# A change to a kernel

A Trainium2 kernel in Tile for eight cores. Each change is traced through the code before it is run; then its result is given, and at the end why.

## The inputs

From the reference program:

~~~python
kernel_name = 'mk_sandwich_d1_jaxref_r4_2a57c9'
_drawn_inputs = setup_float32
def setup_float32(seed: int=0):
    np.random.seed(seed)
    _w = jnp.asarray
    def _L0_attn_setup():
        import math
        import jax, jax.numpy as jnp
        import numpy as np
        NUM_HEAD = 16
        BLOCK_SIZE = 512
        def get_slopes(n):
            def pow2(n):
                start = 2 ** (-2 ** (-(math.log2(n) - 3)))
                return [start * start ** i for i in range(n)]
            if math.log2(n).is_integer():
                return pow2(n)
            c = 2 ** math.floor(math.log2(n))
            return pow2(c) + get_slopes(2 * c)[0::2][:n - c]
        key = jax.random.key(0)
        ks = jax.random.split(key, 5)
        B, T, C = (4, 512, 256)
        x = jax.random.normal(ks[0], (B, T, C), dtype=jnp.float32)
        Wq = 0.02 * jax.random.normal(ks[1], (C, C), dtype=jnp.float32)
        Wk = 0.02 * jax.random.normal(ks[2], (C, C), dtype=jnp.float32)
        Wv = 0.02 * jax.random.normal(ks[3], (C, C), dtype=jnp.float32)
        Wo = 0.02 * jax.random.normal(ks[4], (C, C), dtype=jnp.float32)
        return {'x': x, 'Wq': Wq, 'Wk': Wk, 'Wv': Wv, 'Wo': Wo}
    _L0_attn_in = _L0_attn_setup()
    def _L0_ffn_setup():
        import jax, jax.numpy as jnp
        import numpy as np
        B, S, H, I, E, TOP_K = (1, 512, 256, 512, 8, 2)
        key = jax.random.key(0)
        ks = jax.random.split(key, 6)
        x = jax.random.normal(ks[0], (B, S, H), dtype=jnp.float32)
        Wr = jax.random.normal(ks[1], (H, E), dtype=jnp.float32) * (1.0 / np.sqrt(H))
        br = jnp.zeros((E,), dtype=jnp.float32)
        W1 = jax.random.normal(ks[2], (E, H, I), dtype=jnp.float32) * (1.0 / np.sqrt(H))
        W3 = jax.random.normal(ks[3], (E, H, I), dtype=jnp.float32) * (1.0 / np.sqrt(H))
        W2 = jax.random.normal(ks[4], (E, I, H), dtype=jnp.float32) * (1.0 / np.sqrt(I))
        return {'x': x, 'Wr': Wr, 'br': br, 'W1': W1, 'W3': W3, 'W2': W2}
    _L0_ffn_in = _L0_ffn_setup()
    _d = {'L0_attn_x': _L0_attn_in['x'], 'L0_attn_Wq': _L0_attn_in['Wq'], 'L0_attn_Wk': _L0_attn_in['Wk'], 'L0_attn_Wv': _L0_attn_in['Wv'], 'L0_attn_Wo': _L0_attn_in['Wo'], 'L0_ffn_Wr': _L0_ffn_in['Wr'], 'L0_ffn_br': _L0_ffn_in['br'], 'L0_ffn_W1': _L0_ffn_in['W1'], 'L0_ffn_W3': _L0_ffn_in['W3'], 'L0_ffn_W2': _L0_ffn_in['W2']}
    _x0 = _d['L0_attn_x']
    _d['L0_attn_x'] = jax.random.normal(jax.random.fold_in(jax.random.key(0), 1), (1, 4096, 256), dtype=_x0.dtype)
    del _x0
    return _d
def setup_float32(seed=0):
    import zlib
    import numpy as np
    out = dict(_drawn_inputs(seed))
    spreads = {'L0_ffn_br': (0.0, 0.1)}
    factors = {}
    for name, (base, spread) in spreads.items():
        noise = np.random.default_rng([zlib.crc32(name.encode()), seed]).standard_normal(out[name].shape)
        drawn = base * np.exp(spread * noise) if base else spread * noise
        out[name] = jnp.asarray(drawn.astype(out[name].dtype))
    for name, factor in factors.items():
        out[name] = (out[name] * factor).astype(out[name].dtype)
    return out
def setup_inputs():
    return {k: jnp.asarray(v).astype(jnp.bfloat16) for k, v in setup_float32(0).items()}
~~~

## The kernel

This version passes the check below.

~~~python
import math
import ml_dtypes
import numpy as np
import concourse.bass as bass
from concourse import mybir
F32 = mybir.dt.float32
F16 = mybir.dt.float16
BF16 = mybir.dt.bfloat16
U32 = mybir.dt.uint32
ALU = mybir.AluOpType
ACTF = mybir.ActivationFunctionType
AX = mybir.AxisListType
NH, HD, T, C, E, I = 16, 16, 4096, 256, 8, 512
NQ = T // 8
SLOPES = [2.0 ** (-0.5 * (h + 1)) for h in range(NH)]
VS = 1.0 / 16.0
BMAX = 2.0
WIN = 2 * BMAX + 12.0
VG = 4 * 4 * (HD + 1)
VF = VG + 8
CF = C + 8
ORDER = (1, 3, 2, 0)
WAFTER = 6
BUDGET = 1
KR = 28
def input_shard_spec():
    return {}
def _pieces(v):
    out = []
    v = np.asarray(v, np.float64)
    for _ in range(3):
        p = v.astype(np.float32).astype(ml_dtypes.bfloat16)
        out.append(p)
        v = v - p.astype(np.float64)
    return out
def _tables():
    j = np.arange(T)
    jl = j % 64
    jh = j - jl
    kb = np.ones((12, T), ml_dtypes.bfloat16)
    for i in range(3):
        kb[3 + 2 * i] = jh
        kb[4 + 2 * i] = jl
    qb = np.zeros((4, 9, 4, NQ), ml_dtypes.bfloat16)
    t = np.arange(NQ)
    for g in range(4):
        for hq in range(4):
            s = SLOPES[4 * g + hq]
            for i, p in enumerate(_pieces(-s * 8 * t)):
                qb[hq, i, g] = p
            for i, p in enumerate(_pieces(s)):
                qb[hq, 3 + 2 * i, g] = p
                qb[hq, 4 + 2 * i, g] = p
    mask = np.zeros((8, 128, 128), ml_dtypes.bfloat16)
    sel = np.zeros((128, 16), ml_dtypes.bfloat16)
    p = np.arange(128)
    for hq in range(4):
        for u in range(16):
            sel[32 * hq + u, u] = 1
            for c in range(8):
                mask[c, 32 * hq + u] = np.where(p > 8 * u + c, -1e30, 0.0)
    cen = np.eye(C) - 1.0 / C
    blk = np.zeros((128, 32), ml_dtypes.bfloat16)
    for hq in range(4):
        blk[32 * hq : 32 * hq + 32, 8 * hq : 8 * hq + 8] = 1
    far = (np.arange(1024)[None, :] - 8 * p[:, None]).astype(np.float16)
    return kb, qb, mask, sel, cen.astype(ml_dtypes.bfloat16), blk, far
def _pieces_of(a, h, windowed):
    n = NQ
    if windowed:
        n = 16 + math.ceil(WIN / SLOPES[h] / 8)
    bins, cur, used = [], [], 0
    for kc in range(8 * a + 8):
        q0 = max(0, 16 * kc - 128 * a)
        q1 = min(128, 16 * kc + n - 128 * a)
        while q1 > q0:
            room = 512 - used
            if room == 0 or (kc >= 8 * a and q0 == 16 * kc - 128 * a and room < 16):
                bins.append((h, cur, used))
                cur, used = [], 0
                continue
            w = min(room, q1 - q0)
            cur.append((kc, q0, q0 + w, used))
            used += w
            q0 += w
    bins.append((h, cur, used))
    return bins
def _slots(a, windowed):
    slots, rest = [], []
    def width(todo, h):
        return (-len(todo[h]), -todo[h][0][2], h)
    for g in (3, 2, 1, 0):
        todo = {h: _pieces_of(a, h, windowed) for h in range(4 * g, 4 * g + 4)}
        used = []
        while True:
            left = sorted((h for h in todo if todo[h]), key=lambda h: width(todo, h))
            if len(left) < 2:
                break
            fresh = [h for h in left if h not in used]
            two = fresh[:2] if len(fresh) >= 2 else left[:2]
            slots.append([todo[h].pop(0) for h in two])
            used = two if len(fresh) >= 2 and not used else []
        for h in todo:
            rest += todo[h]
    while rest:
        one = rest.pop(0)
        other = next((o for o in rest if o[0] % 4 != one[0] % 4), None)
        if other is not None:
            rest.remove(other)
        slots.append([one] + ([other] if other else []))
    return slots
def _runs(starts):
    out, i = [], 0
    while i < len(starts):
        if i + 1 == len(starts):
            out.append((starts[i], 16, 1))
            break
        step, k = starts[i + 1] - starts[i], 2
        while i + k < len(starts) and starts[i + k] - starts[i + k - 1] == step:
            k += 1
        out.append((starts[i], step, k))
        i += k
    return out
def kernel(tc, ins, outs):
    nc = tc.nc
    x, wq, wk, wv, wo = (ins["L0_attn_" + n] for n in ("x", "Wq", "Wk", "Wv", "Wo"))
    wr, br, w1, w3, w2 = (ins["L0_ffn_" + n] for n in ("Wr", "br", "W1", "W3", "W2"))
    out = outs[0]
    groups = [list(range(8))]
    kb_np, qb_np, mask_np, sel_np, cen_np, blk_np, far_np = _tables()
    kb_d = nc.inline_tensor(kb_np, name="kbias")
    qb_d = nc.inline_tensor(qb_np, name="qbias")
    mask_d = nc.inline_tensor(mask_np, name="cmask")
    sel_d = nc.inline_tensor(sel_np, name="csel")
    cen_d = nc.inline_tensor(cen_np, name="ccen")
    blk_d = nc.inline_tensor(blk_np, name="cblk")
    far_d = nc.inline_tensor(far_np, name="cfar")
    idb_d = nc.inline_tensor(np.eye(128).astype(ml_dtypes.bfloat16), name="idb")
    id16_d = nc.inline_tensor(np.eye(128, dtype=np.float16), name="id16")
    id32_d = nc.inline_tensor(np.eye(128, dtype=np.float32), name="id32")
    iota_d = nc.inline_tensor(np.tile(np.arange(8, dtype=np.float32), (128, 1)), name="iota8")
    core_d = nc.inline_tensor(np.broadcast_to(np.arange(8, dtype=np.float32)[:, None, None], (8, 128, 1)).copy(), name="corec")
    pid = nc.sync.partition_id()
    from contextlib import ExitStack
    with ExitStack() as st:
        st.enter_context(tc.manual_schedule(engines={mybir.EngineType.PE, mybir.EngineType.Activation, mybir.EngineType.DVE}))
        cst = st.enter_context(tc.sbuf_pool(name="cst", bufs=1))
        wkp = st.enter_context(tc.sbuf_pool(name="wkp", bufs=3))
        pp = st.enter_context(tc.sbuf_pool(name="pp", bufs=6))
        early = ExitStack()
        stp = early.enter_context(tc.sbuf_pool(name="stp", bufs=1))
        sps = st.enter_context(tc.psum_pool(name="sps", bufs=2))
        ops = st.enter_context(tc.psum_pool(name="ops", bufs=1))
        gps = st.enter_context(tc.psum_pool(name="gps", bufs=2))
        def misc(shape, dt):
            return gps.tile(shape, dt, name="gu", tag="gu")
        xf = x[:, :, :].rearrange("o t d -> (o t) d")
        xk = stp.tile([128, 4, C], BF16, name="xk")
        xq = cst.tile([128, 4, C], BF16, name="xq")
        nc.sync.dma_start(
            out=xk[:], in_=xf.rearrange("(r i p) d -> r p i d", r=8, i=4)[bass.ds(pid, 1)].rearrange("o p i d -> (o p) i d")
        )
        wk_s = stp.tile([128, 2, C], BF16, name="wk_s")
        wv_s = stp.tile([128, 2, C], BF16, name="wv_s")
        wq_s = stp.tile([128, 2, C], BF16, name="wq_s")
        wo_s = cst.tile([128, 2, C], BF16, name="wo_s")
        cen = stp.tile([128, 2, C], BF16, name="cen")
        idb = cst.tile([128, 128], BF16, name="idbs")
        id16 = cst.tile([128, 128], F16, name="id16s")
        id32 = cst.tile([128, 128], F32, name="id32s")
        nc.scalar.dma_start(out=wk_s[:], in_=wk[:, :].rearrange("(k p) m -> p k m", p=128))
        nc.scalar.dma_start(out=cen[:], in_=cen_d[:, :].rearrange("(k p) m -> p k m", p=128))
        nc.scalar.dma_start(out=idb[:], in_=idb_d[:, :])
        nc.gpsimd.dma_start(out=wq_s[:], in_=wq[:, :].rearrange("(k p) m -> p k m", p=128))
        nc.gpsimd.dma_start(out=wv_s[:], in_=wv[:, :].rearrange("(k p) m -> p k m", p=128))
        nc.sync.dma_start(
            out=xq[:], in_=xf.rearrange("(a p r) d -> r p a d", a=4, p=128)[bass.ds(pid, 1)].rearrange("o p a d -> (o p) a d")
        )
        blk = stp.tile([128, 32], BF16, name="blk")
        warm = cst.tile([1, 8], F32, name="warm")
        nc.vector.memset(warm[:], 0.0)
        nc.scalar.activation(warm[:], warm[:], ACTF.Exp)
        kall = cst.tile([128, 4, T], BF16, name="kall")
        vall = cst.tile([128, 4, 8, VF], F16, name="vall")
        qb = stp.tile([128, 4, NQ], BF16, name="qb")
        mhalf = cst.tile([128, 8], F32, name="mhalf")
        nc.gpsimd.memset(mhalf[:], -0.5)
        nc.gpsimd.memset(qb[:], 0.0)
        for hq in range(4):
            nc.sync.dma_start(out=kall[32 * hq + 16 : 32 * hq + 28, 3, :], in_=kb_d[:, :])
        for hq in range(4):
            nc.sync.dma_start(out=qb[32 * hq + 16 : 32 * hq + 25, :, :], in_=qb_d[hq])
        sel = cst.tile([128, 16], BF16, name="sel")
        nc.sync.dma_start(out=sel[:], in_=sel_d[:, :])
        mask = cst.tile([128, 128], BF16, name="mask")
        nc.sync.dma_start(out=mask[:], in_=mask_d[bass.ds(pid, 1), :, :].rearrange("o p u -> (o p) u"))
        core = cst.tile([128, 1], F32, name="core")
        nc.sync.dma_start(out=core[:], in_=core_d[bass.ds(pid, 1), :, :].rearrange("o p u -> (o p) u"))
        nc.sync.dma_start(out=blk[:], in_=blk_d[:, :])
        for g in (2, 1, 0):
            for hq in range(4):
                nc.sync.dma_start(out=kall[32 * hq + 16 : 32 * hq + 28, g, :], in_=kb_d[:, :])
        nc.sync.dma_start(out=wo_s[:], in_=wo[:, :].rearrange("(k p) m -> p k m", p=128))
        nc.sync.dma_start(out=id32[:], in_=id32_d[:, :])
        nc.sync.dma_start(out=id16[:], in_=id16_d[:, :])
        iota8 = cst.tile([128, 8], F32, name="iota8s")
        nc.sync.dma_start(out=iota8[:], in_=iota_d[:, :])
        wr_s = cst.tile([128, 2, E], BF16, name="wr_s")
        nc.sync.dma_start(out=wr_s[:], in_=wr[:, :].rearrange("(k p) m -> p k m", p=128))
        br_s = cst.tile([128, E], BF16, name="br_s")
        nc.sync.dma_start(out=br_s[:], in_=br.rearrange("(o e) -> o e", o=1).to_broadcast([128, E]))
        w1_s = cst.tile([128, E, 2, I], BF16, name="w1_s")
        w3_s = cst.tile([128, E, 2, I], BF16, name="w3_s")
        w2_s = cst.tile([128, E, 4, C], BF16, name="w2_s")
        one16 = cst.tile([1, 512], F16, name="one16")
        ones1 = cst.tile([128, 1], F16, name="ones1")
        wkp_s = stp.tile([128, 2, NH, 32], F16, name="wkp_s")
        wqp_s = stp.tile([128, 2, NH, 32], F16, name="wqp_s")
        wvp_s = stp.tile([128, 2, C], F16, name="wvp_s")
        nc.vector.memset(wkp_s[:], 0.0)
        nc.vector.memset(wqp_s[:], 0.0)
        nc.vector.memset(one16[:], 0.0)
        nc.vector.memset(ones1[:], 1.0)
        vloc = stp.tile([128, 4, VF], F16, name="vloc")
        nc.gpsimd.memset(vloc[:], 1.0)
        vl4 = vloc[:, :, 0:VG].rearrange("p g (i h d) -> p g i h d", i=4, h=4)
        va = vall[:, :, :, 0:VG].rearrange("p g r (i h d) -> p g r i h d", i=4, h=4)
        def centred(w, dst, padded):
            ps = sps.tile([128, 2, 512], F32, name="sp", tag="sp")
            for mb in range(2):
                for k in range(2):
                    nc.tensor.matmul(ps[:, mb, 0:C], lhsT=cen[:, k, 128 * mb : 128 * mb + 128], rhs=w[:, k, :], start=k == 0, stop=k == 1)
            if padded:
                nc.scalar.mul(dst[:, :, :, 0:HD], ps[:, :, 0:C].rearrange("p k (h d) -> p k h d", h=NH), 16.0)
            else:
                nc.scalar.mul(dst[:], ps[:, :, 0:C], 16.0)
        def rstd(mv, eps, name, n=1):
            ve = wkp.tile([128, n], F32, name="ve", tag="ve")
            nc.vector.tensor_scalar_add(ve[:], mv[:, :, 1], eps)
            r = wkp.tile([128, n], F32, name="rs", tag="rs")
            nc.gpsimd.tensor_tensor(r[:], ve[:], mhalf[:, 0:n], ALU.pow)
            return r
        def turn(xt, name):
            xT = stp.tile([128, 2, NQ], BF16, name="xT" + name)
            for k in range(2):
                tp = misc([128, NQ], BF16)
                for i in range(4):
                    nc.tensor.transpose(tp[:, 128 * i : 128 * i + 128], xt[:, i, 128 * k : 128 * k + 128], idb[:])
                nc.scalar.copy(xT[:, k, :], tp[:])
            return xT
        def stats(xt, mv):
            s6 = wkp.tile([128, 4, 6], F32, name="s64", tag="s64")
            for i in range(4):
                nc.vector.bn_stats(s6[:, i, :], xt[:, i, :])
            for i in range(4):
                nc.vector.bn_aggr(mv[:, i, :], s6[:, i, :])
        def halves(r, name):
            hl = wkp.tile([128, 2, 4], BF16, name="hl" + name)
            nc.vector.tensor_copy(hl[:, 0, :], r[:])
            nc.vector.tensor_tensor(hl[:, 1, :], r[:], hl[:, 0, :], ALU.subtract)
            return hl
        def along(hl, rb):
            for i in range(4):
                for u in range(2):
                    nc.tensor.matmul(
                        rb[:, 128 * i : 128 * i + 128], lhsT=hl[:, u, i : i + 1].to_broadcast([128, 128]), rhs=idb[:],
                        start=u == 0, stop=u == 1,
                    )
        def proj_mm(w, xT, g, ps):
            for k in range(2):
                nc.tensor.matmul(ps, lhsT=w[:, k, 4 * g : 4 * g + 4, :], rhs=xT[:, k, :], start=k == 0, stop=k == 1)
        def scale(dst, ps, sc, rb):
            nc.vector.scalar_tensor_tensor(dst, ps, sc, rb[:], ALU.mult, ALU.mult)
        def norm2(sq, g, ps):
            nc.tensor.matmul(ps[32 * g : 32 * g + 32, :], lhsT=blk[:], rhs=sq[:], start=True, stop=True, tile_position=(0, 32 * g))
        kloc = stp.tile([128, 4, NQ], BF16, name="kloc")
        qraw = stp.tile([128, 4, NQ], BF16, name="qraw")
        qh = cst.tile([128, 4, NQ], BF16, name="qh")
        mvk = wkp.tile([128, 4, 2], F32, name="mvk")
        mvq = wkp.tile([128, 4, 2], F32, name="mvq")
        heat = misc([128, 512], F32)
        for _ in range(4):
            nc.tensor.matmul(
                heat[:], lhsT=wkp_s[:, 0, 0:4, :], rhs=wkp_s[:, 0].rearrange("p h r -> p (h r)"), start=True, stop=True
            )
        centred(wk_s, wkp_s, True)
        xkT = turn(xk, "k")
        stats(xk, mvk)
        rk = rstd(mvk, 1e-5, "k", 4)
        k3 = ops.tile([128, NQ], F32, name="k3ps", tag="o")
        proj_mm(wkp_s, xkT, 3, k3[:])
        centred(wq_s, wqp_s, True)
        k3s = stp.tile([128, NQ], F32, name="raw", tag="raw")
        nc.scalar.copy(k3s[:], k3[:])
        xqT = turn(xq, "q")
        stats(xq, mvq)
        ka = sps.tile([128, 2, 512], F32, name="sp", tag="sp")
        proj_mm(wkp_s, xkT, 2, ka[:, 0, :])
        hlk = halves(rk, "k")
        rv = wkp.tile([128, 4], F32, name="rv")
        nc.vector.tensor_scalar_mul(rv[:], rk[:], VS / 16)
        rbk = ops.tile([128, NQ], F32, name="rbk", tag="y")
        along(hlk, rbk)
        rq = rstd(mvq, 1e-5, "q", 4)
        scale(kloc[:, 3, :], k3s[:], 1 / 16, rbk)
        centred(wv_s, wvp_s, False)
        q3 = ops.tile([128, NQ], F32, name="q3ps", tag="o")
        proj_mm(wqp_s, xqT, 3, q3[:])
        hlq = halves(rq, "q")
        q3s = stp.tile([128, NQ], F32, name="raw", tag="raw")
        nc.scalar.copy(q3s[:], q3[:])
        rbq = misc([128, NQ], F32)
        along(hlq, rbq)
        rbks = stp.tile([128, NQ], F32, name="rbks")
        nc.scalar.copy(rbks[:], rbk[:])
        proj_mm(wkp_s, xkT, 1, ka[:, 1, :])
        scale(qraw[:, 3, :], q3s[:], 1 / 64, rbq)
        nc.vector.tensor_tensor(qh[:, 3, :], qraw[:, 3, :], qb[:, 3, :], ALU.add)
        scale(kloc[:, 2, :], ka[:, 0, :], 1 / 16, rbks)
        vps = []
        for i2 in range(2):
            if i2 == 0:
                ps = misc([128, 2, C], F32)[:]
            else:
                ps = sps.tile([128, 2, 512], F32, name="sp", tag="sp")[:, 0, :].rearrange("p (b c) -> p b c", b=2)
            for b in range(2):
                for k in range(2):
                    nc.tensor.matmul(
                        ps[:, b, :], lhsT=xkT[:, k, 128 * (2 * i2 + b) : 128 * (2 * i2 + b) + 128], rhs=wvp_s[:, k, :],
                        start=k == 0, stop=k == 1,
                    )
            vps.append(ps)
        rbqs = stp.tile([128, NQ], F32, name="rbqs")
        for i in range(4):
            src = vps[i // 2][:, i % 2, :].rearrange("p (g h d) -> p g h d", g=4, h=4)
            nc.scalar.mul(vl4[:, :, i, :, 0:HD], src, rv[:, i : i + 1])
        nc.scalar.copy(rbqs[:], rbq[:])
        k0 = ops.tile([128, NQ], F32, name="k0ps", tag="o")
        proj_mm(wkp_s, xkT, 0, k0[:])
        q2 = ops.tile([128, NQ], F32, name="q2ps", tag="y")
        proj_mm(wqp_s, xqT, 2, q2[:])
        q1 = misc([128, NQ], F32)
        proj_mm(wqp_s, xqT, 1, q1[:])
        q0 = misc([128, NQ], F32)
        proj_mm(wqp_s, xqT, 0, q0[:])
        scale(kloc[:, 1, :], ka[:, 1, :], 1 / 16, rbks)
        scale(kloc[:, 0, :], k0[:], 1 / 16, rbks)
        for g, ps in ((2, q2), (1, q1), (0, q0)):
            scale(qraw[:, g, :], ps[:], 1 / 64, rbqs)
            nc.vector.tensor_tensor(qh[:, g, :], qraw[:, g, :], qb[:, g, :], ALU.add)
        def largest(src, eng, ps):
            sqs = []
            for g in (3, 2, 1, 0):
                sq = stp.tile([128, NQ], BF16, name="sq", tag="sq", bufs=4)
                eng.tensor_tensor(sq[:], src[:, g, :], src[:, g, :], ALU.mult)
                sqs.append((g, sq))
            for g, sq in sqs:
                yield None
                norm2(sq, g, ps)
            mx = wkp.tile([128, 1], F32, name="n2mx")
            nc.vector.reduce_max(mx[:], ps[:], axis=AX.X)
            yield mx
        def key_norms():
            for kmx in largest(kloc, nc.vector, ops.tile([128, NQ], F32, name="nk", tag="y")):
                yield
            nc.vector.tensor_scalar_min(vloc[:, 0, VG : VG + 1], kmx[:], 60000.0)
        steps = [(a, slot) for a in ORDER for slot in _slots(a, True)]
        sc, ex = {}, {}
        def open_o():
            o_ps = ops.tile([128, 4, 128], F32, name="o_ps", tag="o")
            nc.tensor.matmul(o_ps[:].rearrange("p g q -> p (g q)"), lhsT=one16[0:1, 0:128], rhs=one16[:], start=True, stop=False, skip_group_check=True)
            return o_ps
        def scores(a, slots):
            outs, work = [], []
            for i, slot in enumerate(slots):
                s_ps = sps.tile([128, 2, 512], F32, name="sp", tag="sp")
                mine = []
                for b, (h, cur, used) in enumerate(slot):
                    for n, (kc, q0, q1, off) in enumerate(cur):
                        mine.append((n, b, 32 * (h % 4), h // 4, kc, q0, q1, off))
                outs.append((s_ps, mine))
                work += [(w[0], i, w[1], w[2:], s_ps) for w in mine]
            for n, i, b, (r, g, kc, q0, q1, off), s_ps in sorted(work, key=lambda w: w[:3]):
                nc.tensor.matmul(
                    s_ps[:, b, off : off + q1 - q0],
                    lhsT=kall[r : r + KR, g, 128 * kc : 128 * kc + 128],
                    rhs=qh[r : r + KR, g, 128 * a + q0 : 128 * a + q1],
                    start=n == 0, stop=False, skip_group_check=True,
                )
            late = []
            for i, slot in enumerate(slots):
                for b, (h, cur, used) in enumerate(slot):
                    runs = _runs([off for kc, q0, _, off in cur if q0 == 16 * kc - 128 * a])
                    late += [(n, i, b, 32 * (h % 4), run) for n, run in enumerate(runs)]
            for n, i, b, r, (s0, step, cnt) in sorted(late):
                v = outs[i][0][:, b, s0 : s0 + 16]
                m = sel[r : r + 32, :]
                if cnt > 1:
                    v = bass.AP(v.tensor, v.offset, [list(v.ap[0]), [step, cnt], [1, 16]])
                    m = m.unsqueeze(1).to_broadcast([32, cnt, 16])
                nc.tensor.matmul(v, lhsT=mask[r : r + 32, :], rhs=m, start=False, stop=False, skip_group_check=True)
            return outs
        def expo(slot, s_ps):
            p_sb = pp.tile([128, 2, 512], F16, name="p_sb", tag="p")
            useds = [bn[2] for bn in slot]
            lo = min(useds)
            first = nc.scalar.activation(p_sb[:, 0 : len(slot), 0:lo], s_ps[:, 0 : len(slot), 0:lo], ACTF.Exp)
            for b, u in enumerate(useds):
                if u > lo:
                    nc.scalar.activation(p_sb[:, b, lo:u], s_ps[:, b, lo:u], ACTF.Exp)
            return p_sb, first
        def weigh(o_ps, todo):
            jobs = sorted(((w[0], i, w[1], w, p_sb) for i, (work, p_sb) in enumerate(todo) for w in work), key=lambda j: j[:3])
            jobs = [j[3:] for j in jobs]
            for (n, b, r, g, kc, q0, q1, off), p_sb in jobs:
                nc.tensor.matmul(
                    o_ps[r : r + HD + 1, g, q0:q1],
                    lhsT=va[:, g, kc // 4, kc % 4, r // 32, :],
                    rhs=p_sb[:, b, off : off + q1 - q0],
                    start=False, stop=False, skip_group_check=True, tile_position=(0, r),
                )
        flag = cst.tile([128, 1], F32, name="flag")
        def check_bound():
            for qmx in largest(qraw, nc.gpsimd, misc([128, NQ], F32)):
                yield
            kmx = wkp.tile([128, 1], F32, name="kmxa")
            nc.vector.reduce_max(kmx[:], vall[:, 0, :, VG : VG + 1].rearrange("p r o -> p (r o)"), axis=AX.X)
            nc.vector.tensor_tensor(qmx[:], qmx[:], kmx[:], ALU.mult)
            over = wkp.tile([128, 1], F16, name="over")
            nc.vector.tensor_scalar(over[:], qmx[:], BMAX * BMAX * 0.97, None, ALU.is_gt)
            for _ in range(3):
                yield
            fl = misc([128, 1], F32)
            nc.tensor.matmul(fl[:], lhsT=over[:].to_broadcast([128, 128]), rhs=ones1[:], start=True, stop=True)
            nc.vector.tensor_copy(flag[:], fl[:])
            early.close()
            late = st.enter_context(tc.sbuf_pool(name="late", bufs=1))
            hold["first"] = late.tile([128, 8, CF], BF16, name="first")
            hold["gath"] = late.tile([128, 3, 8, C], BF16, name="gath")
        def load_experts(after):
            first = None
            for e in range(E):
                for d, w, k in ((w1_s, w1, "(k p) i -> p k i"), (w3_s, w3, "(k p) i -> p k i"), (w2_s, w2, "(k p) i -> p k i")):
                    one = nc.sync.dma_start(out=d[:, e], in_=w[e, :, :].rearrange(k, p=128))
                    if first is None:
                        first = one
                        tc.add_manual_dep(
                            one.ins, after.ins.name,
                            mybir.DependencyInfo(mybir.DependencyClass.Sync, mybir.DependencyReason.DATA),
                            reason="the expert weights follow the keys and values",
                        )
        x1s, x2ts, cws = {}, {}, {}
        hold = {}
        def row_max(a):
            far = wkp.tile([128, 1024], F16, name="far", bufs=1)
            nc.sync.dma_start(out=far[:], in_=far_d[:, :])
            farm = wkp.tile([128, 1024], BF16, name="farm", bufs=1)
            nc.vector.tensor_scalar(farm[:], far[:], core[:], -1e30, ALU.is_gt, ALU.mult)
            m = wkp.tile([128, NH], F32, name="rmx")
            for h in range(NH):
                r, g = 32 * (h % 4), h // 4
                mj = wkp.tile([128, 8], F32, name="mj")
                for j in range(a + 1):
                    ps = sps.tile([128, 2, 512], F32, name="sp", tag="sp")
                    for b in range(2):
                        k0 = 1024 * j + 512 * b
                        nc.tensor.matmul(
                            ps[:, b, :], lhsT=qh[r : r + KR, g, 128 * a : 128 * a + 128], rhs=kall[r : r + KR, g, k0 : k0 + 512],
                            start=True, stop=True,
                        )
                    for b in range(2):
                        pf = ps[:, b, :]
                        if j == a:
                            sm = wkp.tile([128, 512], F32, name="smk", bufs=1)
                            nc.vector.tensor_tensor(sm[:], pf, farm[:, 512 * b : 512 * b + 512], ALU.add)
                            pf = sm[:]
                        nc.vector.reduce_max(mj[:, 2 * j + b : 2 * j + b + 1], pf, axis=AX.X)
                nc.vector.reduce_max(m[:, h : h + 1], mj[:, 0 : 2 * a + 2], axis=AX.X)
            mp = wkp.tile([128, NH, 32], BF16, name="mp")
            nc.vector.memset(mp[:], 0.0)
            nc.vector.tensor_scalar_mul(m[:], m[:], -1.0)
            for i in range(3):
                nc.vector.tensor_copy(mp[:, :, 25 + i], m[:])
                if i < 2:
                    nc.vector.tensor_tensor(m[:], m[:], mp[:, :, 25 + i], ALU.subtract)
            tp = misc([128, 4, 128], BF16)
            for g in range(4):
                nc.tensor.transpose(tp[:, g, :], mp[:, 4 * g : 4 * g + 4, :].rearrange("p h r -> p (h r)"), idb[:])
            nc.vector.tensor_tensor(qh[:, :, 128 * a : 128 * a + 128], qh[:, :, 128 * a : 128 * a + 128], tp[:], ALU.add)
        def post(a, o_ps):
            o_sb = wkp.tile([128, 4, 128], F32, name="o_sb", bufs=2)
            nc.vector.tensor_copy(o_sb[:], o_ps[:])
            yield
            yield
            t_ps = misc([128, 4, 128], F32)
            for g in range(4):
                nc.tensor.transpose(t_ps[:, g, :], o_sb[:, g, :], id32[:])
            tv = t_ps[:].rearrange("p g (h r) -> p (g h) r", h=4)
            rl = wkp.tile([128, NH, 1], F32, name="rl")
            nc.vector.reciprocal(rl[:], tv[:, :, HD : HD + 1])
            on = wkp.tile([128, NH, HD], F16, name="on")
            nc.vector.tensor_tensor(on[:], tv[:, :, 0:HD], rl[:].to_broadcast([128, NH, HD]), ALU.mult)
            for _ in range(2):
                yield
            t2 = misc([128, 2, 128], F16)
            onf = on[:].rearrange("p h d -> p (h d)")
            for k in range(2):
                nc.tensor.transpose(t2[:, k, :], onf[:, 128 * k : 128 * k + 128], id16[:])
            onT = wkp.tile([128, 2, 128], F16, name="onT")
            nc.vector.tensor_copy(onT[:], t2[:])
            yield
            a_ps = misc([128, C], F32)
            for k in range(2):
                nc.tensor.matmul(a_ps[:], lhsT=onT[:, k, :], rhs=wo_s[:, k, :], start=k == 0, stop=k == 1)
            at = wkp.tile([128, C], F32, name="at", bufs=1)
            nc.scalar.copy(at[:], a_ps[:])
            s6 = wkp.tile([128, 6], F32, name="s6", tag="s6")
            nc.vector.bn_stats(s6[:], at[:])
            mv = wkp.tile([128, 1, 2], F32, name="mvp")
            nc.vector.bn_aggr(mv[:, 0, :], s6[:])
            r = rstd(mv, 1e-5 * VS * VS, "a")
            yield
            yield
            x1 = wkp.tile([128, C], F32, name="x1", bufs=4)
            nc.vector.tensor_scalar(x1[:], at[:], mv[:, 0, 0:1], r[:], ALU.subtract, ALU.mult)
            nc.vector.tensor_tensor(x1[:], x1[:], xq[:, a, :], ALU.add)
            x1s[a] = x1
            s6 = wkp.tile([128, 6], F32, name="s6", tag="s6")
            nc.vector.bn_stats(s6[:], x1[:])
            mv = wkp.tile([128, 1, 2], F32, name="mvp")
            nc.vector.bn_aggr(mv[:, 0, :], s6[:])
            r = rstd(mv, 1e-5, "b")
            yield
            yield
            xh = wkp.tile([128, C], F16, name="xh2", bufs=2)
            nc.vector.tensor_scalar(xh[:], x1[:], mv[:, 0, 0:1], r[:], ALU.subtract, ALU.mult)
            yield
            t3 = misc([128, 2, 128], F16)
            for k in range(2):
                nc.tensor.transpose(t3[:, k, :], xh[:, 128 * k : 128 * k + 128], id16[:])
            x2t = wkp.tile([128, 2, 128], F16, name="x2t")
            nc.vector.tensor_copy(x2t[:], t3[:])
            x2ts[a] = x2t
            ready.extend((a, e, half) for e in range(E) for half in range(2))
            yield
            l_ps = misc([128, E], F32)
            for k in range(2):
                nc.tensor.matmul(l_ps[:], lhsT=x2t[:, k, :], rhs=wr_s[:, k, :], start=k == 0, stop=k == 1)
            lg = wkp.tile([128, E], F32, name="lg")
            nc.vector.tensor_tensor(lg[:], l_ps[:], br_s[:], ALU.add)
            mx = wkp.tile([128, 8], F32, name="mx")
            ix = wkp.tile([128, 8], U32, name="ix")
            nc.vector.max(mx[:], lg[:])
            nc.vector.max_index(ix[:], mx[:], lg[:])
            ixf = wkp.tile([128, 2], F32, name="ixf")
            nc.vector.tensor_copy(ixf[:], ix[:, 0:2])
            th = wkp.tile([128, 1], F32, name="th")
            df = wkp.tile([128, 1], F32, name="df")
            nc.vector.tensor_tensor(df[:], mx[:, 0:1], mx[:, 1:2], ALU.subtract)
            yield
            nc.scalar.activation(th[:], df[:], ACTF.Tanh, scale=0.5)
            yield
            wgt = wkp.tile([128, 2], F32, name="wgt")
            nc.vector.tensor_scalar(wgt[:, 0:1], th[:], 0.5, 0.5, ALU.mult, ALU.add)
            nc.vector.tensor_scalar(wgt[:, 1:2], th[:], -0.5, 0.5, ALU.mult, ALU.add)
            c1 = wkp.tile([128, E], F32, name="c1")
            nc.vector.tensor_scalar(c1[:], iota8[:], ixf[:, 0:1], wgt[:, 0:1], ALU.is_equal, ALU.mult)
            c2 = wkp.tile([128, E], F32, name="c2")
            nc.vector.tensor_scalar(c2[:], iota8[:], ixf[:, 1:2], wgt[:, 1:2], ALU.is_equal, ALU.mult)
            cw = wkp.tile([128, E], F32, name="cw")
            nc.vector.tensor_tensor(cw[:], c1[:], c2[:], ALU.add)
            cws[a] = cw
        pipe = {"h": None, "y": []}
        ys, accs = {}, {}
        def gate_up(a, e, half, wide):
            gu = (sps.tile([128, 2, 2, 128], F32, name="sp", tag="sp") if wide else misc([128, 2, 2, 128], F32))
            src = x2ts[a]
            for v, w in ((0, w1_s), (1, w3_s)):
                for j in range(2):
                    ic = 2 * half + j
                    for k in range(2):
                        nc.tensor.matmul(gu[:, v, j, :], lhsT=w[:, e, k, 128 * ic : 128 * ic + 128], rhs=src[:, k, :], start=k == 0, stop=k == 1)
            return gu
        def gating(gu, late):
            th = wkp.tile([128, 2, 128], F32, name="tht")
            hh = wkp.tile([128, 2, 128], BF16, name="hht", bufs=4)
            if late:
                nc.scalar.activation(th[:], gu[:, 0], ACTF.Silu)
                nc.vector.scalar_tensor_tensor(hh[:], th[:], 2.0, gu[:, 1], ALU.mult, ALU.mult)
                return hh
            nc.scalar.activation(th[:], gu[:, 0], ACTF.Tanh, scale=0.5)
            gg = wkp.tile([128, 2, 128], F32, name="ggt")
            nc.vector.scalar_tensor_tensor(gg[:], th[:], 1.0, gu[:, 0], ALU.add, ALU.mult)
            nc.vector.tensor_tensor(hh[:], gg[:], gu[:, 1], ALU.mult)
            return hh
        def second(a, e, half, hh, late):
            if half == 0:
                ys[a] = ops.tile([128, C], F32, name="y_ps", tag="o" if late and e % 2 else "y")
            for j in range(2):
                ic = 2 * half + j
                nc.tensor.matmul(ys[a][:], lhsT=hh[:, j, :], rhs=w2_s[:, e, ic, :], start=ic == 0, stop=ic == 3)
            if half == 0:
                return
            while a not in cws:
                beside(1)
            c = cws[a][:, e : e + 1]
            if e == 0:
                accs[a] = wkp.tile([128, C], F32, name="acc", bufs=2)
                nc.scalar.mul(accs[a][:], ys[a][:], c)
            elif late and not posts:
                nc.vector.scalar_tensor_tensor(accs[a][:], ys[a][:], c, accs[a][:], ALU.mult, ALU.add)
            else:
                yc = wkp.tile([128, C], F32, name="yc", bufs=2)
                nc.scalar.mul(yc[:], ys[a][:], c)
                nc.gpsimd.tensor_tensor(accs[a][:], accs[a][:], yc[:], ALU.add)
            if e == E - 1:
                dones.append(done(a, accs[a]))
                background()
        def unit(u, wide=False, late=False):
            gate(late)
            if len(pipe["y"]) > (2 if u is not None else 0):
                one, hh = pipe["y"].pop(0)
                second(*one, hh, late)
            pipe["h"] = (u, gate_up(*u, wide)) if u is not None else None
        def gate(late=False):
            h, pipe["h"] = pipe["h"], None
            if h is not None:
                pipe["y"].append((h[0], gating(h[1], late)))
        def drain(late=False):
            while pipe["h"] is not None or pipe["y"]:
                unit(None, late=late)
            while dones:
                background()
        def done(a, yt):
            yield
            s6 = wkp.tile([128, 6], F32, name="s6", tag="s6")
            nc.vector.bn_stats(s6[:], yt[:])
            mv = wkp.tile([128, 1, 2], F32, name="mvp")
            nc.vector.bn_aggr(mv[:, 0, :], s6[:])
            r = rstd(mv, 4e-5, "c")
            nc.vector.tensor_scalar_sub(yt[:], yt[:], mv[:, 0, 0:1])
            yield
            yield
            ob = wkp.tile([128, CF], BF16, name="ob")
            nc.vector.scalar_tensor_tensor(ob[:, 0:C], yt[:], r[:], x1s[a][:], ALU.mult, ALU.add)
            if a == ORDER[0]:
                nc.vector.tensor_copy(ob[:, C:CF], flag[:].to_broadcast([128, CF - C]))
            obs[a] = ob
        dones = []
        def background():
            for gen in list(dones):
                if next(gen, "end") == "end":
                    dones.remove(gen)
        obs = {}
        def send(a):
            n = CF if a == ORDER[0] else C
            to = hold["first" if a == ORDER[0] else "gath"]
            to = to[:] if a == ORDER[0] else to[:, ORDER.index(a) - 1]
            with tc.collective(replica_groups=groups, shared_outs=[to], sems=1) as cc:
                (rs,) = cc.sems
                inc = cc.remote_dma_broadcast_einops(to, obs[a][:, 0:n], remote_sem=rs, repeat="R p f -> S p R f")
                cc.wait_inc(rs, inc, acquire=[to])
            nc.sync.dma_start(out=out[:, :, :].rearrange("o (a p r) d -> a p (o r) d", a=4, p=128)[a], in_=to[:, :, 0:C])
        order = ORDER
        last = {a: max(n for n, st_ in enumerate(steps) if st_[0] == a) for a in order}
        ready, posts, sent = [], [], []
        o_of, pend = {}, []
        def beside(count):
            for _ in range(count):
                if posts:
                    pa, gen = posts[0]
                    if next(gen, "end") == "end":
                        posts.pop(0)
                background()
            for d in list(obs):
                if d not in sent and not posts:
                    send(d)
                    sent.append(d)
        def fill(n):
            if ready and n >= 0:
                unit(ready.pop(0))
        def exp_of(n):
            if n < len(steps) and n not in ex:
                ex[n] = expo(steps[n][1], sc[n][0])
        def score(ns):
            ns = [n for n in ns if n < len(steps) and n not in sc]
            tiles = sorted({steps[n][0] for n in ns}, key=order.index)
            for a in tiles:
                mine = [n for n in ns if steps[n][0] == a]
                for n, o in zip(mine, scores(a, [steps[n][1] for n in mine])):
                    sc[n] = o
        def turn_of(n):
            a = steps[n][0]
            two = bool(ready) and n + 1 <= last[a]
            took = [n, n + 1] if two else [n]
            for m in took:
                exp_of(m)
            gate()
            score([took[-1] + 1, took[-1] + 2] if two else [n + 1, n + 2])
            if not two:
                exp_of(n + 1)
            if n == WAFTER:
                load_experts(ex[n][1])
            if a not in o_of:
                o_of[a] = open_o()
            pend.extend((sc[m][1], ex[m][0]) for m in took)
            if len(pend) >= 2 or took[-1] == last[a]:
                weigh(o_of[a], pend)
                pend.clear()
            if took[-1] == last[a]:
                posts.append((a, post(a, o_of[a])))
            for m in took:
                if n >= 4:
                    beside(1)
                if two:
                    gate()
                    exp_of(m + 2)
                fill(m)
            return took[-1] + 1
        kslots = kall[:].rearrange("p g (r t) -> p g r t", r=8)
        kparts = {(g, hq): kslots[32 * hq : 32 * hq + 16, g] for g in range(4) for hq in range(4)}
        with tc.collective(
            replica_groups=groups, shared_outs=[*kparts.values(), *(vall[:, g] for g in range(4))], sems=8
        ) as cc:
            tot = {}
            def send_k(g):
                tot[g] = 0
                for hq in range(4):
                    tot[g] += cc.remote_dma_broadcast_einops(
                        kparts[g, hq], kloc[32 * hq : 32 * hq + 16, g], remote_sem=cc.sems[g], repeat="R p t -> S p R t"
                    )
            def send_v(g):
                tot[4 + g] = cc.remote_dma_broadcast_einops(
                    vall[:, g], vloc[:, g], remote_sem=cc.sems[4 + g], repeat="R p f -> S p R f"
                )
            def wait_k(g):
                cc.wait_inc(cc.sems[g], tot[g], acquire=[kparts[g, hq] for hq in range(4)])
            def wait_v(g):
                cc.wait_inc(cc.sems[4 + g], tot[4 + g], acquire=[vall[:, g]])
            send_k(3)
            send_v(3)
            send_k(2)
            wait_k(3)
            for n in (0, 1):
                sc[n] = scores(steps[n][0], [steps[n][1]])[0]
            ex[0] = expo(steps[0][1], sc[0][0])
            send_k(1)
            send_v(2)
            wait_k(2)
            wait_v(3)
            send_k(0)
            send_v(1)
            norms = key_norms()
            n = 0
            while n < 5:
                n = turn_of(n)
                next(norms, None)
            for _ in norms:
                pass
            wait_v(2)
            send_v(0)
            for g in (1, 0):
                wait_k(g)
                wait_v(g)
        dones.append(check_bound())
        while n < len(steps):
            n = turn_of(n)
        wide = False
        while posts or ready:
            late = True
            beside(1)
            for _ in range(1):
                if ready:
                    wide = not wide
                    unit(ready.pop(0), wide, late)
        drain(True)
        for d in obs:
            if d not in sent:
                send(d)
        anyf = wkp.tile([1, 1], F32, name="anyf")
        nc.vector.reduce_max(anyf[:], hold["first"][0:1, :, C], axis=AX.X)
        anyi = cst.tile([1, 1], mybir.dt.int32, name="anyi")
        nc.vector.tensor_copy(anyi[:], anyf[:])
        redo = nc.values_load(anyi[0:1, 0:1], min_val=0, max_val=128)
        with tc.If(redo > 0):
            cws.clear()
            for a in range(4):
                row_max(a)
                o_ps = open_o()
                for slot in _slots(a, False):
                    s_ps, work = scores(a, [slot])[0]
                    weigh(o_ps, [(work, expo(slot, s_ps)[0])])
                for _ in post(a, o_ps):
                    pass
                ready.clear()
                for e in range(E):
                    for half in range(2):
                        unit((a, e, half))
                drain()
                send(a)
~~~

## The check

Each version is built for the chip and then run in the instruction-level simulator with its race detector on. The run must end, and the outputs must be finite and agree with the reference within bounds. A version can fail by a data race, a semaphore race, a deadlock, NaN or inf, wrong values, a read of memory that it has not written, or a refusal by the build. The simulator fills memory that was never written with NaN and refuses most reads of bytes that still belong to an earlier tile. Tile gives a tile its slot at its first write; tiles of one tag take their slots in the order in which the code first writes them, while other ready work may be reordered; a deadlock over slots is found when the kernel is built.

## Change 1, to the kernel above

~~~diff
--- before.py
+++ after.py
@@ -488,13 +488,13 @@
                 nc.tensor.transpose(tp[:, g, :], mp[:, 4 * g : 4 * g + 4, :].rearrange("p h r -> p (h r)"), idb[:])
             nc.vector.tensor_tensor(qh[:, :, 128 * a : 128 * a + 128], qh[:, :, 128 * a : 128 * a + 128], tp[:], ALU.add)
         def post(a, o_ps):
-            o_sb = wkp.tile([128, 4, 128], F32, name="o_sb", bufs=2)
+            o_sb = wkp.tile([128, 4, 128], F16, name="o_sb", bufs=2)
             nc.vector.tensor_copy(o_sb[:], o_ps[:])
             yield
             yield
-            t_ps = misc([128, 4, 128], F32)
+            t_ps = misc([128, 4, 128], F16)
             for g in range(4):
-                nc.tensor.transpose(t_ps[:, g, :], o_sb[:, g, :], id32[:])
+                nc.tensor.transpose(t_ps[:, g, :], o_sb[:, g, :], id16[:])
             tv = t_ps[:].rearrange("p g (h r) -> p (g h) r", h=4)
             rl = wkp.tile([128, NH, 1], F32, name="rl")
             nc.vector.reciprocal(rl[:], tv[:, :, HD : HD + 1])
@@ -689,6 +689,9 @@
                 mine = [n for n in ns if steps[n][0] == a]
                 for n, o in zip(mine, scores(a, [steps[n][1] for n in mine])):
                     sc[n] = o
+        def keep_warm():
+            y = ops.tile([128, 2 * C], F32, name="idle", tag="y")
+            nc.tensor.matmul(y[:], lhsT=wo_s[:, 0, 0:128], rhs=wo_s[:].rearrange("p k m -> p (k m)"), start=True, stop=True)
         def turn_of(n):
             a = steps[n][0]
             two = bool(ready) and n + 1 <= last[a]
@@ -696,6 +699,8 @@
             for m in took:
                 exp_of(m)
             gate()
+            if not two and n >= 5 and not ys:
+                keep_warm()
             score([took[-1] + 1, took[-1] + 2] if two else [n + 1, n + 2])
             if not two:
                 exp_of(n + 1)
~~~

### Trace

1. The diff in order.
 - `o_sb` goes from F32 to F16 (pool wkp, bufs=2).
 - `t_ps` goes from F32 to F16 (tag "gu").
 - The four transposes take `id16` instead of `id32`.
 - New `keep_warm` adds a PSUM tile of 128 x 512 F32 on tag "y" of `ops` (bufs=1) and one matmul reading `wo_s`.
 - `turn_of` calls it between `gate()` and `score(...)` when `not two and n >= 5 and not ys`.

2. Range of `o_sb`. Can F16 overflow? The bias gives each score an extra s*(j - 8t), at most 7s at the newest key. The checked bound limits the q·k part to about 2. With s = 0.707 the row sum is at most e^2 * e^4.95 / (1 - e^-0.707), about 2,060. With s = 1/256 it is about 7.4 * 256, or 1,900. Both lie far below 65,504. `vloc` holds values scaled by `VS` = 1/16, so numerators are smaller. No inf arises from the copy.

3. Smallness and precision. A row always includes a recent key, so the denominator is not near zero and `nc.vector.reciprocal(rl[:], ...)` stays finite. F16 rounding is about 2^-11 relative. The numerator is of order 0.02 or more, where the subnormal step is about 6e-8. `p_sb`, `on` and `onT` are already F16, so the added error is of the size already carried. A few near-tied expert choices could move, which is a small risk to the values.

4. Unwritten bytes in `o_sb`? `weigh` writes only rows r to r+16 of each 32. `open_o` first writes all 128 x 512 with `start=True` from `one16`, which is memset to 0.0. So rows 17 to 31 are zero and the copy reads written memory.

5. Transpose legality. Input, identity and output are F16, as in the `t2` transposes. The Trainium skill says that a 2-byte transpose writes pairs as 4-byte words and is right for unit step with even, aligned runs. Each output is 128 elements of 2 bytes, starting at 256*g bytes: aligned and even. `t_ps` takes 1 KiB of one "gu" bank. VectorE reads F16 from PSUM in `tv`, with row step 64 bytes and offset 32 for the denominator; the skill page on PSUM allows reads of any dtype at element alignment. `id16` is loaded by DMA before use, so Tile orders the read. `id32` becomes loaded and unread, which harms nothing.

6. `keep_warm` shapes. `wo_s` is 128 x 2 x 256 BF16. The lhsT is 128 x 128; the rearranged rhs is 128 x 512. The output is 512 F32 columns, 2 KiB, exactly one bank. Slot "y" already holds `nk` at 128 x 512 F32, so it does not grow. The banks remain 4 + 2 + 2 = 8.

7. Slot "y" over time. Could "idle" be written while another tile lives there? The users are `rbk`, `q2`, `nk`, then `y_ps`. For turns 0 to 4 the guard `n >= 5` is false. `for _ in norms: pass` runs before n = 5, so the last reader of `nk`, `nc.vector.reduce_max(mx[:], ps[:], ...)`, is in code order before the first idle matmul. That reduce depends only on earlier `norm2` matmuls, so PE waiting on it forms no cycle.

8. Idle after idle, and against `y_ps`. Successive idle tiles are written by PE only; each has one accessor and is released after its own matmul, like the never-read `heat` tile. `ys[a]` is set in `second` at the first y tile, and from then `not ys` is false for good. A middle turn such as n = 6 frees its idle tile before anything else claims "y". At the end of the first block `ready` fills, units start, `ys` becomes non-empty and the calls cease. Thus no idle request can fall between the halves of an open y accumulation.

9. Neighbouring matmuls and engines. The scores go to "sp" banks, the open group `o_ps` to "o", and idle to "y". The idle `start=True` clears bits only in its own 2 KiB bank. No engine reads the idle tile, and PE waits for the last reader of `nk` in that slot (step 7), so no collision arises there.

10. `wo_s` arrival. It is loaded by an early sync DMA that waits on nothing from the later PE stream, and `cst` outlives `early.close()`. The redo branch does not call `turn_of`.

11. Weighing. Nothing found breaks ordering, space or legality. The riskiest new access is the idle matmul in slot "y", closed by `n >= 5` after the drained `norms` and by `not ys`. The remaining doubt is F16 precision ahead of routing. The forecast is a pass.

Verdict before the run: it passes the check (chance of passing: 90 in 100).

### Result

The version passed the check.

## Why change 1 passed

A near version deadlocked:

~~~text
concourse.bass_interp.DeadlockException: Deadlock detected!
Tile idle_2196 (needed by I-2197, InstMatmult from kernel.py::694) is waiting for a slot of tag 'y' of pool 'ops' (bufs=1); all of that tag's slots are held by y_ps_2164.
If the tiles on a line above must be live at the same time, raise bufs= for their tag or give some of them another tag.
Core 0, ins I-2199, InstMatmult from kernel.py::384 deadlocked waiting for instruction I-2197, InstMatmult from kernel.py::694 to start in instruction I-2199
Core 0, ins I-2200, InstMatmult from kernel.py::384 deadlocked waiting for instruction I-2199, InstMatmult from kernel.py::384 to start in instruction I-2200
[cut]
~~~

From that version to this one:

~~~diff
--- before.py
+++ after.py
@@ -700,5 +700,5 @@
                 exp_of(m)
             gate()
-            if not two and n >= 5:
+            if not two and n >= 5 and not ys:
                 keep_warm()
             score([took[-1] + 1, took[-1] + 2] if two else [n + 1, n + 2])
~~~

The riskiest place is slot "y" of `ops` (bufs=1). `second` takes `y_ps` at `half == 0`, but the slot is freed only after the `half == 1` matmuls and the readout, such as `nc.scalar.mul(yc[:], ys[a][:], c)`. Those are issued from a later `unit`.

A turn can be `not two` with an expert still open: `two` needs `n + 1 <= last[a]`, so it is false in a turn that starts at a block's last step, and also when `ready` is empty. An idle matmul issued there stands on the manually scheduled PE stream ahead of the second half. It needs the slot, and the slot needs matmuls behind it.

The near version's message shows this: `idle_2196` waits for tag 'y', held by `y_ps_2164`. I-2199 waits on I-2197, and I-2200 on I-2199. They are score matmuls written after `keep_warm()`: the message gives kernel.py::384, and counting back from the diff's line numbers, that is the first `nc.tensor.matmul(` in `scores`. The holder was between its halves: `second` writes the `half == 1` matmuls and the readout in one call, so a `y_ps` that can never be released before a later idle matmul still lacks that call.

The rule comes from the message and from the order in the code. `and not ys` keeps it: `ys[a]` is set when the first `y_ps` is made, and `ys` is never cleared, so every idle tile precedes every `y_ps`. Before that, `n >= 5` puts the calls after the drained `norms`, and so after the reader of `nk`.

The F16 transposes write aligned, even runs, and `id16` matches their dtype.

The trace in hindsight. Step 8 decided it, with step 7 for the earlier tenant `nk`.

Step 8 has one false detail: "At the end of the first block `ready` fills". In `post`, `ready.extend` follows ten yields, so it runs on the eleventh advance of that generator, well after the block's last turn. Idle calls can therefore continue into the next block. The conclusion stands, since it rests on `ys`.

Step 3 guessed at "The numerator is of order 0.02 or more": a signed weighted sum has no such floor in the code. The own key does keep the denominator clear of zero while the bound holds.

The pass settles, for these inputs, the doubt about F16 ahead of routing, and shows no slot cycle. It settles nothing about the chip.

To carry over. When a filler matmul takes a single-buffer PSUM tag on a manually ordered engine, check that no other tile of that tag is open at the call, with its remaining matmuls issued later on the same engine; here `n >= 5` and `not ys` together ensure it.
